# A change to a kernel

A Trainium2 kernel in raw Bass. Each change is traced through the code before it is run; then its result is given, and at the end why.

## The inputs

From the reference program:

~~~python
kernel_name = 'mk_cond_seq_d2_seqx_r8_97dd11'
~~~

The reference program's inputs, by name, type and shape:

~~~text
x: float32 [16, 128, 144]
cond_1152: float32 [16, 144]
L0_cond_W_qkv: float32 [144, 432]
L0_cond_b_qkv: float32 [432]
L0_cond_W_proj: float32 [144, 144]
L0_cond_b_proj: float32 [144]
L0_cond_W_fc1: float32 [144, 576]
L0_cond_b_fc1: float32 [576]
L0_cond_W_fc2: float32 [576, 144]
L0_cond_b_fc2: float32 [144]
L0_cond_W_ada: float32 [144, 864]
L0_cond_b_ada: float32 [864]
L1_cond_P: float32 [144, 64]
L1_cond_W: float32 [2016, 144]
L1_cond_b: float32 [2016]
~~~

## The kernel

This version passes the check below. Parts that the changes do not touch are left out, as marked.

~~~python
from contextlib import ExitStack
from math import factorial
import concourse.bass as bass
from concourse import mybir
ALU = mybir.AluOpType
ACT = mybir.ActivationFunctionType
AX = mybir.AxisListType
F32 = mybir.dt.float32
BF16 = mybir.dt.bfloat16
I32 = mybir.dt.int32
class Links:
    def __init__(self, eng, sem, apart=None):
        self.eng, self.sem, self.base, self.n, self.apart = eng, sem, 0, 0, apart
    def link(self, ins):
        self.n += 1
        ins.then_inc(self.sem, 1)
        wait(self.eng, self.sem, self.base + self.n, self.apart)
    def mark(self, ins):
        self.n += 1
        ins.then_inc(self.sem, 1)
        return self.n
    def need(self, mark):
        wait(self.eng, self.sem, self.base + mark, self.apart)
    def paired(self, body, per, first, loop_first, loop_last, last):
        for b in range(first, loop_first):
            body(b, b % 2)
        with self.eng.Fori(loop_first // 2, (loop_last + 1) // 2) as i:
# ... lines 28 to 33 left out
        self.n += per * (loop_last - loop_first + 1)
        for b in range(loop_last + 1, last + 1):
            body(b, b % 2)
def wait(eng, sem, value, apart=None):
    if isinstance(value, int) and value <= 0:
        return
    eng.wait_ge(sem, value)
    if apart is not None and not isinstance(value, int):
        eng.sem_inc(apart, 1)
def adaln_block_then_rotation(nc, x, cond, W_qkv, b_qkv, W_proj, b_proj, W_fc1, b_fc1, W_fc2, b_fc2,
                              W_ada, b_ada, P, W, bvec, gates_dram, out):
    B, L, C = x.shape
    H = 16
    D = C // H
    FF = W_fc1.shape[1]
    RD = P.shape[1]
    NSK = W.shape[0]
    EPS = 1e-6
    SCALE = float(D) ** -0.5
    C1, C2 = 128, C - 128
    K2 = C2 + 1
    SL = 64
    NP6 = 6 * D
    NC = B // 2
    FK = FF // 128
    FR = FF - 128 * FK
    WP = 126
    WK = NSK // WP
    QB = RD // B
    N_ID, N_ALL, N_FILL = 8, 11, 21
    SQ = 4
    DEG = 12
    THETA = 1.58
    XSQ = 12
    assert B >= DEG + SQ and L == 128 and NSK == RD * (RD - 1) // 2 and WP * WK == NSK and B % 2 == 0
    with ExitStack() as ctx:
        def sb(name, shape, dt=F32):
            return ctx.enter_context(nc.sbuf_tensor(name, shape, dt))
        def sem(name):
            return ctx.enter_context(nc.semaphore(name))
        bank = [ctx.enter_context(nc.psum_tensor(f"bank{i}", [128, 512], F32)) for i in range(8)]
# ... lines 75 to 116 left out
        QT = [[sb(f"QT{p}{n}", [128, H // 4, 128], BF16) for n in range(2)] for p in range(2)]
        KT = [[sb(f"KT{p}{n}", [128, 2, H // 4, 128], BF16) for n in range(2)] for p in range(2)]
        v144 = sb("v144", [128, C])
        V = [sb(f"V{p}", [128, H, 32]) for p in range(2)]
        nmax = sb("nmax", [128, 2, 8])
        nmr = sb("nmr", [128, 2, 8])
        NM = sb("NM", [128, 2, SL], BF16)
        NMT = sb("NMT", [128, 128], BF16)
        E = sb("E", [128, 4, 4, 128])
        Osb = sb("Osb", [128, 512])
        rsum = sb("rsum", [128, 128])
        ON = sb("ON", [128, 4, 128])
# ... lines 129 to 134 left out
        UT = sb("UT", [128, C])
        U1, U2 = sb("U1", [C1, RD]), sb("U2", [C2, RD])
        ET = sb("ET", [RD, 2, RD])
        PT = sb("PT", [RD, C])
        Z = sb("Z", [128, 3 * RD])
# ... lines 140 to 173 left out
        (s_xn, s_xnT, s_hT, s_qkv, s_qk32, s_v144, s_V, s_hi, s_rest, s_mid, s_lo, s_QKp, s_QKT, s_S, s_max, s_nm,
         s_nmT, s_NMT, s_ST, s_E, s_pv, s_on, s_proj, s_x1, s_st1) = (
            sem(n) for n in ("s_xn", "s_xnT", "s_hT", "s_qkv", "s_qk32", "s_v144", "s_V", "s_hi", "s_rest", "s_mid", "s_lo",
                             "s_QKp", "s_QKT", "s_S", "s_max", "s_nm", "s_nmT", "s_NMT", "s_ST", "s_E", "s_pv",
                             "s_on", "s_proj", "s_x1", "s_st1"))
        s_zm, s_sel, s_Grow, s_Gstep, s_root, s_Brow, s_Bstep, s_O, s_sums, s_rsum, s_div, s_pr = (
            sem(n) for n in ("s_zm", "s_sel", "s_Grow", "s_Gstep", "s_root", "s_Brow", "s_Bstep", "s_O", "s_sums", "s_rsum", "s_div", "s_pr"))
        s_diag, s_dred, s_usc, s_ETp, s_ET, s_UTp, s_UT, s_Up, s_U, s_Mp, s_M = (
            sem(n) for n in ("s_diag", "s_dred", "s_usc", "s_ETp", "s_ET", "s_UTp", "s_UT", "s_Up", "s_U", "s_Mp", "s_M"))
# ... lines 183 to 185 left out
        def slot(h):
            g, p = h // 2, h % 2
            return g, p, 2 * (g // 4) + p, g % 4
        def head(q, i):
            return 2 * (4 * (q // 2) + i) + q % 2
        def within(b, first, last):
            return not isinstance(b, int) or first <= b <= last
        def normalizing(b):
            return within(b, -2, B - 3)
        def prepares(b):
            return within(b, -1, B - 2)
        def scoring(b):
            return within(b, 0, B - 1)
        def weighing(b):
            return within(b, 1, B)
        def closing(b):
            return within(b, 2, B + 1)
        ATTENTION = (-2, 2, DEG - 1, B + 1)
        MLP = (-1, 4, B - 3, B + 2)
        def only(b, step):
            return isinstance(b, int) and b == step
        def term(b):
            return within(b, 2, DEG)
        def squaring(b):
            return isinstance(b, int) and DEG + 2 <= b < DEG + 2 + SQ
        def parts_of(stack, first, n, step):
            slots = stack[:, :, 0:NP6].rearrange("p h (s d) -> p h s d", d=D)
            return slots[:, :, first:first + (n - 1) * step + 1:step, :]
        PLACES = (((0, 3, 1), (3, 2, 2), (4, 1, 1)), ((2, 3, 1), (0, 2, 5), (1, 1, 1)))
        def heads_of(t, which):
            return t[:, which, :].rearrange("p (h a d) -> p h a d", h=H, a=1)
# ... lines 217 to 247 left out
            def store(b):
                wait(sp, m_out, b + 1)
                sp.dma_start(out[bass.ds(b, 1), :, :].rearrange("a t c -> t (a c)"),
                             x_all[:, bass.ds(b, 1), :].rearrange("p a c -> p (a c)")).then_inc(s_out, 16)
# ... lines 252 to 256 left out
        def _(pool):
# ... lines 258 to 260 left out
            def make(ins, done):
                made[done] = made.get(done, 0) + 1
                ins.then_inc(done, 1)
                pool.wait_ge(done, made[done])
            def diagonal(t, own=slice(0, 128)):
                size = t.shape[1]
                make(nc.gpsimd.affine_select(out=t, in_=zeros[own, 0:size], compare_op=ALU.not_equal, fill=1.0,
                                             base=0, pattern=[[-1, size]], channel_multiplier=1), k_id)
            def below_diagonal(t, own, fill):
                make(nc.gpsimd.affine_select(out=t, in_=zeros[own, 0:RD], compare_op=ALU.is_ge, fill=fill,
                                             base=0, pattern=[[1, RD]], channel_multiplier=-1), k_id)
# ... lines 272 to 295 left out
            assert made[k_all] == N_ALL
            def inverse_roots(first, last, seen, n, done):
                wait(pool, seen, n, s_apart[0])
                var = mv[:, first:last, 1:2].rearrange("p b a -> p (b a)")
                link(nc.gpsimd.tensor_scalar(rstd[:, first:last], var, EPS, None, ALU.add))
                nc.gpsimd.tensor_tensor(rstd[:, first:last], rstd[:, first:last], mhalf[:, first:last],
                                        ALU.pow).then_inc(done, 1)
            inverse_roots(0, B, s_var1, 1, s_rstd1)
            def rest(b, which, stack):
                wait(pool, s_hi, 2 * b + 1 + which, s_apart[0])
                wait(pool, s_lo, 2 * b, s_apart[0])
                nc.gpsimd.tensor_tensor(heads_of(res, which), heads_of(qk32, which),
                                        parts_of(stack, PLACES[which][0][0], 1, 1), ALU.subtract).then_inc(s_rest, 1)
            def low(b, which, stack):
                wait(pool, s_mid, 2 * b + 1 + which, s_apart[0])
                nc.gpsimd.tensor_tensor(parts_of(stack, *PLACES[which][2]), heads_of(res, which),
                                        parts_of(stack, PLACES[which][1][0], 1, 1), ALU.subtract).then_inc(s_lo, 1)
            def selector(k, n):
                wait(pool, s_Brow, k - 3, s_apart[0])
                nc.gpsimd.tensor_copy(sel[:, n, :], ident[:, bass.ds(k, 1)].to_broadcast([128, 128])).then_inc(s_sel, 1)
            def square_root(k):
                wait(pool, s_Gstep, k + 1, s_apart[0])
                at = bass.ds(k, 1)
                link(nc.gpsimd.tensor_tensor(root[:, at], rec[:, at], mhalf[:, 0:1], ALU.pow))
                nc.gpsimd.tensor_tensor(nroot2[:, at], root[:, at], mtwo[:, :], ALU.mult).then_inc(s_root, 1)
            def masked_column(k):
                wait(pool, s_Bstep, k, s_apart[0])
                nc.gpsimd.tensor_tensor(zm[:, :], Z[:, bass.ds(k + 2 * RD, 1)], negmask[:, bass.ds(k, 1)],
                                        ALU.mult).then_inc(s_zm, 1)
            def coefficient(b):
                nc.gpsimd.tensor_tensor(ckI[:, :], ident[:, :], coef[:, bass.ds(b - 2, 1)].to_broadcast([128, 128]),
                                        ALU.mult).then_inc(s_ck, 1)
            def spread_values(b, parity):
                wait(pool, s_v144, b + 1, s_apart[0])
                wait(pool, s_pv, 4 * b - 4, s_apart[0])
                nc.gpsimd.tensor_copy(V[parity][:, :, 0:D], v144[:, :].rearrange("p (h d) -> p h d", h=H)).then_inc(s_V, 1)
            def added(b):
                wait(pool, s_pr, b + 2, s_apart[0])
                xb = x_all[:, bass.ds(b, 1), :].rearrange("p a c -> p (a c)")
                nc.gpsimd.tensor_tensor(xb, xb, tmp[:, :], ALU.add).then_inc(s_x1, 1)
            def scales_of_U():
                pool.wait_ge(s_Bstep, RD)
                nc.gpsimd.tensor_tensor(dG[:, :], Z[:, 0:RD], eye2[:, :], ALU.mult).then_inc(s_diag, 1)
                nc.gpsimd.tensor_tensor(dB[:, :], Z[:, 2 * RD:3 * RD], eye2[:, :], ALU.mult).then_inc(s_diag, 1)
                pool.wait_ge(s_dred, 2)
                link(nc.gpsimd.tensor_tensor(usc[:, 2:3], usc[:, 0:1], mhalf[:, 0:1], ALU.pow))
                link(nc.gpsimd.tensor_scalar(usc[:, 3:4], usc[:, 1:2], 0.0, -2.0, ALU.is_ge, ALU.mult))
                nc.gpsimd.tensor_scalar(usc[:, 0:1], usc[:, 3:4], 1.0, usc[:, 2:3], ALU.add, ALU.mult).then_inc(s_usc, 1)
            def attention(b, parity):
                for q in range(4):
                    if q == 1 and only(b, B):
                        scales_of_U()
                        inverse_roots(0, B - 2, s_var2, 1, s_rstd2)
                    if q == 3 and closing(b):
                        added(b - 2)
                    if scoring(b):
                        square_root(QB * b + q)
                        masked_column(QB * b + q)
                    if q == 0 and term(b):
                        coefficient(b)
                    if q == 0 and prepares(b):
                        rest(b + 1, 0, qs)
                        rest(b + 1, 1, ks)
                    if q == 1 and prepares(b):
                        low(b + 1, 0, qs)
                        low(b + 1, 1, ks)
                    if scoring(b) and not (isinstance(b, int) and b == B - 1 and q > 0):
                        selector(QB * b + q + 3, (q + 3) % 4)
                    if q == 0 and scoring(b):
                        spread_values(b, parity)
            for k in range(3):
                selector(k, k)
            lk.paired(attention, QB, *ATTENTION)
            inverse_roots(B - 2, B, s_var2, 2, s_rstd2)
        @block.scalar
        def _(act):
            lk = Links(act, o_act)
            link = lk.link
            act.dma_start(wada1[:, :], W_ada[0:C1, :]).then_inc(s_lda, 16)
            act.dma_start(wada2[0:C2, :], W_ada[C1:C, :]).then_inc(s_lda, 16)
            act.dma_start(wada2[C2:K2, :], b_ada.rearrange("(a n) -> a n", a=1)).then_inc(s_lda, 16)
            for p in range(2):
                act.dma_start(p1[:, p, :], P[0:C1, :]).then_inc(s_ldP, 16)
                act.dma_start(p2[:, p, :], P[C1:C, :]).then_inc(s_ldP, 16)
            act.dma_start(wqkv1[:, :], W_qkv[0:C1, :]).then_inc(s_ldq, 16)
            act.wait_ge(k_pad, 1)
            act.dma_start(wqkv2[0:C2, :], W_qkv[C1:C, :]).then_inc(s_ldq, 16)
            act.dma_start(wqkv2[C2:K2, :], b_qkv.rearrange("(a n) -> a n", a=1)).then_inc(s_ldq, 16)
            act.wait_ge(s_ldc, 16)
            nc.scalar.activation(sexp[:, :], cond_sb[:, :], ACT.Exp, scale=-1.0).then_inc(s_sil, 1)
            act.wait_ge(k_all, 6)
            nc.scalar.activation(headsel[:, :, :, :].rearrange("p a g t -> p (a g) t"),
                                 hs[:, :, :].rearrange("p a (g t) -> p (a g) t", t=1).to_broadcast([128, 16, 128]),
                                 ACT.Copy).then_inc(k_head, 1)
            for n in range(4):
                wait(act, s_wTp, n + 1)
                nc.scalar.activation(wskT1[:, 504 * n:504 * n + 504], bank[2 * (n % 2)][:, 0:504], ACT.Copy).then_inc(s_wTd1, 1)
            def evacuated(M, bk, seen, n, done):
                act.wait_ge(seen, n)
                nc.scalar.activation(M[:, :, :].rearrange("p c n -> p (c n)"), bank[bk][:, :], ACT.Copy).then_inc(done, 1)
            def generator_entries(first, last):
                for n in range(first, last):
                    wait(act, s_vP, n + 1)
                    nc.scalar.activation(v[:, 1 + 504 * n:505 + 504 * n], bank[5 - 2 * (n % 2)][0:B, 0:504],
                                         ACT.Copy).then_inc(s_v, 1)
            def modulated(b, tp, done, free, freed, row, src):
                wait(act, tp, b + 1)
                wait(act, free, freed)
                for t, m, n in ((hT1[:, :], mod1, C1), (hT2[0:C2, :], mod2, C2)):
                    nc.scalar.activation(t, src[0:n, (0 if n == C1 else 128):(128 if n == C1 else 256)], ACT.Identity,
                                         bias=m[:, row, bass.ds(b, 1)], scale=m[:, row + 1, bass.ds(b, 1)]).then_inc(done, 1)
            def attention(b, parity):
                if weighing(b):
                    act.wait_ge(s_nmT, b)
                    wait(act, s_ST, 4 * b - 4)
                    nc.scalar.activation(NMT[:, :], bank[0][:, 256:320].bitcast(BF16), ACT.Copy).then_inc(s_NMT, 1)
                if prepares(b):
                    wait(act, s_qkv, b + 2)
                    wait(act, s_rest, 2 * b + 2)
                    nc.scalar.activation(qk32[:, 0, :], bank[1][:, 0:C], ACT.Copy, scale=SCALE).then_inc(s_qk32, 1)
                    nc.scalar.activation(qk32[:, 1, :], bank[1][:, C:2 * C], ACT.Copy).then_inc(s_qk32, 1)
                if scoring(b):
                    stacks_transposed(b, parity, 1)
                if prepares(b):
                    wait(act, s_QKp, 2 * b + 2)
                    wait(act, s_qk32, 2 * b + 4)
                    for which, stack in enumerate((qs, ks)):
                        place = PLACES[which][0]
                        nc.scalar.activation(parts_of(stack, *place), heads_of(qk32, which).to_broadcast([128, H, place[1], D]),
                                             ACT.Copy).then_inc(s_hi, 1)
                if only(b, -1):
                    generator_entries(3, 4)
                if closing(b):
                    act.wait_ge(s_pv, 4 * b - 4)
                    nc.scalar.activation(Osb[:, :], bank[5][:, :], ACT.Copy).then_inc(s_O, 1)
                if weighing(b):
                    exponentials(b - 1, 0)
                if prepares(b):
                    for which, stack in enumerate((qs, ks)):
                        place = PLACES[which][1]
                        wait(act, s_rest, 2 * b + 3 + which)
                        nc.scalar.activation(parts_of(stack, *place), heads_of(res, which).to_broadcast([128, H, place[1], D]),
                                             ACT.Copy).then_inc(s_mid, 1)
                if weighing(b):
                    exponentials(b - 1, 1)
                if squaring(b):
                    evacuated(Xm, 0, s_Xp, b - DEG - 1, s_X)
                    evacuated(Ym, 2, s_Xp, b - DEG - 1, s_Y)
                if only(b, B + 1):
                    modulated(0, m_xnT, m_hT, m_fc1, 0, 2, bank[0])
                if prepares(b):
                    wait(act, s_V, b + 1)
                    nc.scalar.activation(v144[:, :], bank[1][:, 2 * C:3 * C], ACT.Copy).then_inc(s_v144, 1)
                    stacks_transposed(b + 1, 1 - parity, 0)
                if term(b):
                    evacuated(Ym, 0, s_typ, b - 1, s_Y)
                if only(b, DEG + 1):
                    evacuated(Xm, 0, s_typ, DEG, s_X)
                if weighing(b):
                    exponentials(b - 1, 2)
                if normalizing(b):
                    modulated(b + 2, s_xnT, s_hT, s_qkv, b + 2, 0, bank[0])
                if weighing(b):
                    exponentials(b - 1, 3)
            def exponentials(b, q):
                act.wait_ge(s_ST, 4 * b + q + 1)
                wait(act, s_sums, b)
                nc.scalar.activation(E[:, q, :, :].rearrange("p i t -> p (i t)"), bank[4][:, :],
                                     ACT.Exp).then_inc(s_E, 1)
            def stacks_transposed(b, parity, n):
                wait(act, s_QKp, 2 * b + n + 1)
                wait(act, s_ST, 4 * b - 6 + 2 * n)
                nc.scalar.activation(QT[parity][n][:, :, :].rearrange("p g t -> p (g t)"),
                                     bank[2][:, 0:256].bitcast(BF16), ACT.Copy).then_inc(s_QKT, 1)
                for p in range(2):
                    own = slice(64 * p, 64 * p + 64)
                    nc.scalar.activation(KT[parity][n][own, p, :, :].rearrange("p g t -> p (g t)"),
                                         bank[2][own, 256:512].bitcast(BF16), ACT.Copy).then_inc(s_QKT, 1)
            act.wait_ge(s_mod, 4)
            act.wait_ge(k_all, N_ALL)
            act.wait_ge(k_fill, N_FILL)
            generator_entries(0, 3)
            lk.paired(attention, 0, *ATTENTION)
            def gelu(b, parity):
                wait(act, m_fc1, b + 1)
                wait(act, m_fc2, b - 1)
                nc.scalar.activation(gT[parity][:, 0:FK, :].rearrange("p k t -> p (k t)"), bank[1][:, :],
                                     ACT.Gelu_apprx_tanh).then_inc(m_gT, 1)
                nc.scalar.activation(gT[parity][0:FR, FK, :], bank[2][0:FR, 0:128], ACT.Gelu_apprx_tanh).then_inc(m_gT, 1)
            def mlp(b, parity):
                if within(b, 0, B - 1):
                    gelu(b, parity)
                if within(b, 0, B - 2):
                    modulated(b + 1, m_xnT, m_hT, m_fc1, b + 1, 2, bank[0])
            lk.paired(mlp, 0, *MLP)
        @block.vector
        def _(dve):
            lk = Links(dve, o_dve)
            link = lk.link
            TT, TS, STT = nc.vector.tensor_tensor, nc.vector.tensor_scalar, nc.vector.scalar_tensor_tensor
            def flat(t):
                return t[:, :, :].rearrange("p c n -> p (c n)")
            def fill(t, value):
                nc.vector.memset(t, value).then_inc(k_fill, 1)
            fill(wskT2[:, :], 0.0)
            fill(wproj[:, :, :], 0.0)
            fill(sT2[:, :], 1.0)
            fill(mhalf[:, :], -0.5)
            fill(mtwo[:, :], -2.0)
            fill(v[:, 0:1], 0.0)
            fill(ones[:, :], 1.0)
            fill(A0[:, :, :], 0.0)
            for p in range(2):
                fill(halves[64 * p:64 * p + 64, 0:128], 0.0)
            fill(hs[:, :, :], 0.0)
            fill(hT2[:, :], 1.0)
            fill(qs[:, :, :], 0.0)
            fill(ks[:, :, :], 0.0)
            fill(NM[:, :, :], 0.0)
            for p in range(2):
                fill(V[p][:, :, :], 0.0)
                fill(gT[p][:, FK, :], 1.0)
            fill(sumsel[:, :, :], 1.0)
            fill(sumrow[:, :, :], 0.0)
            for k in range(DEG - 1):
                lk.mark(nc.vector.memset(coef[:, k:k + 1], 1.0 / factorial(DEG - 2 - k)))
            for i in range(XSQ):
                lk.mark(nc.vector.memset(limit[:, i:i + 1], 2 * (THETA * 2 ** (SQ + i)) ** 2))
                lk.mark(nc.vector.memset(halving[:, i:i + 1], 0.5 ** (i + 1)))
            dve.wait_ge(k_fill, N_FILL)
            for p in range(2):
                lk.mark(nc.vector.memset(V[p][:, :, D:D + 1], 1.0))
                lk.mark(nc.vector.memset(halves[64 * p:64 * p + 64, 64 * p:64 * p + 64], 1.0))
            link(nc.vector.memset(sumsel[:, :, 0:4], 0.0))
            for q in range(4):
                ins = nc.vector.memset(sumsel[:, q, q:q + 1], 1.0)
            link(ins)
            dve.wait_ge(k_id, N_ID)
            dve.wait_ge(s_Gp, 1)
            nc.vector.tensor_copy(Z[:, 0:RD], bank[7][:, 0:RD]).then_inc(s_Z, 1)
            nc.vector.tensor_copy(Z[:, 2 * RD:3 * RD], bank[7][:, RD:2 * RD]).then_inc(s_Z, 1)
            nc.vector.tensor_copy(Z[:, RD:2 * RD], eye2[:, :]).then_inc(s_Z, 1)
            nc.vector.tensor_copy(PT[:, :], bank[7][0:RD, 2 * RD:2 * RD + C]).then_inc(s_Z, 1)
            dve.wait_ge(s_sil, 1)
            link(TS(sexp[:, :], sexp[:, :], 1.0, None, ALU.add))
            link(nc.vector.reciprocal(sexp[:, :], sexp[:, :]))
            TT(sil[:, :], cond_sb[:, :], sexp[:, :], ALU.mult).then_inc(s_sil, 1)
            dve.wait_ge(s_sTp, 1)
            dve.wait_ge(k_id, N_ID)
            nc.vector.tensor_copy(sT1[:, :], bank[6][0:C1, 0:B]).then_inc(s_sT, 1)
            nc.vector.tensor_copy(sT2[0:C2, :], bank[6][0:C2, B:2 * B]).then_inc(s_sT, 1)
            for n in range(4):
                wait(dve, s_wTp, n + 1)
                nc.vector.tensor_copy(wskT2[0:C2, 504 * n:504 * n + 504],
                                      bank[1 + 2 * (n % 2)][0:C2, 0:504]).then_inc(s_wTd2, 1)
                dve.wait_ge(s_ldx[n], 16)
                for b in range(4 * n, 4 * n + 4):
                    ins = nc.vector.bn_stats(stats[:, b, :], x_all[:, b, :])
            link(ins)
            for b in range(B):
                ins = nc.vector.bn_aggr(mv[:, b, :], stats[:, b, :])
            ins.then_inc(s_var1, 1)
# ... lines 558 to 566 left out
            def triangles():
                dve.wait_ge(s_LP, 1)
                TT(A0[:, :, 0:RD - 1].rearrange("p c i -> p i c"),
                   bank[4][:, 0:(RD - 1) * NC].rearrange("p (i c) -> p i c", c=NC),
                   lower[:, 0:RD - 1].rearrange("p (i a) -> p i a", a=1).to_broadcast([128, RD - 1, NC]),
                   ALU.mult).then_inc(s_L, 1)
            def generator():
                dve.wait_ge(s_LTp, 1)
                link(TT(flat(Bm), flat(A0), bank[6][:, :], ALU.subtract))
                link(TT(flat(A0), flat(Bm), flat(Bm), ALU.mult))
                nc.vector.tensor_reduce(rowsq[:, :], A0[:, :, :], AX.X, ALU.add).then_inc(s_rsq, 1)
# ... lines 578 to 581 left out
                def each(t):
                    return t[:, :].rearrange("p (a i) -> p a i", a=1).to_broadcast([128, NC, XSQ])
# ... lines 584 to 593 left out
            def any_over():
                dve.wait_ge(s_anyp, 1)
                link(nc.vector.tensor_reduce(nsc[0:32, 0:1], bank[6][0:32, NC:2 * NC], AX.X, ALU.add))
                nc.vector.tensor_copy(flag[0:1, 0:1], nsc[0:1, 0:1]).then_inc(s_flag, 1)
                dve.wait_ge(s_flag, 1)
                dve.sem_inc(s_pr, 1)
# ... lines 600 to 622 left out
            def normalized(b, free, done):
                wait(dve, free, b)
                TS(xn[:, :], x_all[:, bass.ds(b, 1), :].rearrange("p a c -> p (a c)"),
                   mv[:, bass.ds(b, 1), 0:1].rearrange("p a c -> p (a c)"), rstd[:, bass.ds(b, 1)],
                   ALU.subtract, ALU.mult).then_inc(done, 1)
# ... lines 628 to 657 left out
            def gated(b):
                dve.wait_ge(s_proj, b + 1)
                TT(tmp[:, :], bank[6][:, 0:C],
                   gates[:, bass.ds(b, 1), 0:C].rearrange("p a c -> p (a c)"), ALU.mult).then_inc(s_pr, 1)
            def statistics(b):
                dve.wait_ge(s_x1, b + 1)
                nc.vector.bn_stats(stats[:, bass.ds(b, 1), :].rearrange("p a c -> p (a c)"),
                                   x_all[:, bass.ds(b, 1), :].rearrange("p a c -> p (a c)")).then_inc(s_st1, 1)
            def reciprocal_sums(b):
                dve.wait_ge(s_sums, b + 1)
                nc.vector.reciprocal(rsum[:, :], bank[6][:, 0:128]).then_inc(s_rsum, 1)
            def divided(b):
                dve.wait_ge(s_O, b + 1)
                dve.wait_ge(s_div, b + 1)
                TT(ON[:, :, :].rearrange("p q t -> p (q t)"), Osb[:, :], bank[6][:, :], ALU.mult).then_inc(s_on, 1)
            def variances(first, last):
                dve.wait_ge(s_st1, last)
                for b in range(first, last):
                    ins = nc.vector.bn_aggr(mv[:, b, :], stats[:, b, :])
                ins.then_inc(s_var2, 1)
            def transposed_E():
                dve.wait_ge(s_ETp, 1)
                for p in range(2):
                    nc.vector.tensor_copy(ET[:, p, :], bank[1][0:RD, 512 - RD:512]).then_inc(s_ET, 1)
                dve.wait_ge(s_diag, 2)
                nc.vector.tensor_reduce(usc[:, 0:1], dG[:, :], AX.X, ALU.add).then_inc(s_dred, 1)
                nc.vector.tensor_reduce(usc[:, 1:2], dB[:, :], AX.X, ALU.add).then_inc(s_dred, 1)
            def scaled_UT():
                dve.wait_ge(s_UTp, 1)
                dve.wait_ge(s_usc, 1)
                TS(UT[:, :], bank[1][:, 0:C], usc[:, 0:1], None, ALU.mult).then_inc(s_UT, 1)
            def U_copied():
                dve.wait_ge(s_Up, 1)
                nc.vector.tensor_copy(U1[:, :], bank[1][:, 0:RD]).then_inc(s_U, 1)
                nc.vector.tensor_copy(U2[:, :], bank[1][0:C2, RD:2 * RD]).then_inc(s_U, 1)
            def attention(b, parity):
                for q in range(4):
                    if scoring(b):
                        dve.wait_ge(s_S, 4 * b + q + 1)
                        nc.vector.tensor_reduce(nmax[:, q % 2, 4 * (q // 2):4 * (q // 2) + 4],
                                                bank[3][:, :].rearrange("p (i m) -> p i m", i=4),
                                                AX.X, ALU.max, negate=True).then_inc(s_max, 1)
                    if q == 3 and closing(b):
                        gated(b - 2)
                    if q == 3 and scoring(b):
                        maxima_parts(b)
                    if scoring(b) or q == 0 and within(b, 0, B):
                        eliminations(QB * b + q, scoring(b), not (isinstance(b, int) and QB * b + q == 0))
                    if q == 0 and closing(b):
                        reciprocal_sums(b - 2)
                    if q == 1 and closing(b):
                        divided(b - 2)
                    if q == 2 and normalizing(b):
                        normalized(b + 2, s_xnT, s_xn)
                    if q == 3 and closing(b):
                        statistics(b - 2)
                    if q == 0 and only(b, B):
# ... lines 715 to 735 left out
            def maxima_parts(b):
                dve.wait_ge(s_max, 4 * b + 4)
                wait(dve, s_nmT, b)
                parts = NM[:, :, 0:24].rearrange("p s (g r) -> p s g r", r=3)
                link(nc.vector.tensor_copy(parts[:, :, :, 0], nmax[:, :, :]))
                link(TT(nmr[:, :, :], nmax[:, :, :], parts[:, :, :, 0], ALU.subtract))
                link(nc.vector.tensor_copy(parts[:, :, :, 1], nmr[:, :, :]))
                TT(parts[:, :, :, 2], nmr[:, :, :], parts[:, :, :, 1], ALU.subtract).then_inc(s_nm, 1)
# ... lines 744 to 746 left out
            def products_evacuated(p):
                dve.wait_ge(s_Mp, p + 1)
                for n in range(3):
                    cnt = 3 if n < 2 else 2
                    dst = M_all[:, :, :].rearrange("d (c b) n -> d c b n", b=2)[:, 3 * n:3 * n + cnt, p, :]
                    nc.vector.tensor_copy(dst, bank[5 + n][0:RD, 0:cnt * C].rearrange(
                        "d (c n) -> d c n", c=cnt)).then_inc(s_M, 1)
# ... lines 754 to 782 left out
        def _(pe):
# ... lines 784 to 787 left out
            def twice(t):
                return t.rearrange("p a n -> p (a n)")
# ... lines 790 to 810 left out
                    cols = slice(col * C + c0, col * C + c0 + n)
                    dst = bank[6][0:n, o + B * kind:o + B * kind + B]
                    mm(dst, wada1[:, cols], sT1[:, :], start=True, stop=False)
                    mm(dst, wada2[:, cols], sT2[0:K2, :], start=False, stop=True)
            for n, col in enumerate((2, 5)):
                dst = bank[6][0:B, 128 + C * n:128 + C * n + C]
                mm(dst, sT1[:, :], wada1[:, col * C:col * C + C], start=True, stop=False)
                ins = mm(dst, sT2[0:K2, :], wada2[:, col * C:col * C + C], start=False, stop=True)
            ins.then_inc(s_adaP, 1)
            def generator_entries(first, last):
                for n in range(first, last):
                    wait(pe, s_v, n - 1)
                    dst = bank[5 - 2 * (n % 2)][0:B, 0:504]
                    mm(dst, sT1[:, :], wskT1[:, 504 * n:504 * n + 504], start=True, stop=False)
                    mm(dst, sT2[:, :], wskT2[:, 504 * n:504 * n + 504], start=False, stop=True).then_inc(s_vP, 1)
            def both(c):
                for p in range(2):
                    yield slice(64 * p, 64 * p + 64), slice(RD * c, RD * c + RD)
            def product(bk, lhs, rhs):
                for c in range(NC):
                    for own, cols in both(c):
                        ins = mm(bank[bk][own, cols], lhs[own, c, :], rhs[own, c, :], start=True, stop=True)
                return ins
            def windows(first, last):
                for i in range(first, last):
                    at = (RD - 1) * i - i * (i - 1) // 2 - i
                    for p in range(2):
                        ins = mm(bank[4][64 * p:64 * p + RD, NC * i:NC * i + NC], v[:, at:at + RD],
                                 ident[0:B, p:B:2], start=True, stop=True)
                if last == RD - 1:
                    ins.then_inc(s_LP, 1)
            def matrices_T(M, bk, done):
                for c in range(NC):
                    for own, cols in both(c):
                        ins = mm(bank[bk][own, cols], M[own, c, :], eye2[own, :], start=True, stop=True)
                ins.then_inc(done, 1)
            def horner(b):
                pe.wait_ge(s_ck, b - 1)
                pe.wait_ge(s_Y, b - 1)
                wait(pe, s_NMT, b)
                mm(bank[0][:, :], ckI[:, :], eye8[:, :, :].rearrange("p c n -> p (c n)"), start=True, stop=False)
                for c in range(NC):
                    for own, cols in both(c):
                        ins = mm(bank[0][own, cols], Bm[own, c, :], Ym[own, c, :], start=False, stop=(c == NC - 1))
                ins.then_inc(s_typ, 1)
            def squared(b):
                pe.wait_ge(s_X, b - DEG - 1)
                pe.wait_ge(s_Y, b - 2)
                wait(pe, s_NMT, min(b, B))
                wait(pe, s_QKT, min(6 * b + 6, 6 * B))
                product(0, Ym, Xm)
                product(2, Xm, Ym).then_inc(s_Xp, 1)
            def transposed(b, src_ready, done, free, freed):
                wait(pe, src_ready, b + 1)
                wait(pe, free, freed)
                pe.transpose(bank[0][:, 0:128], xn[:, 0:C1], ident[:, :])
                pe.transpose(bank[0][0:C2, 128:256], xn[:, C1:C], ident[:, :]).then_inc(done, 1)
            def qkv(b):
                pe.wait_ge(s_hT, 2 * b + 2)
                wait(pe, s_qk32, 2 * b)
                wait(pe, s_v144, b)
                mm(bank[1][:, 0:3 * C], hT1[:, :], wqkv1[:, :], start=True, stop=False)
                mm(bank[1][:, 0:3 * C], hT2[:, :], wqkv2[:, :], start=False, stop=True).then_inc(s_qkv, 1)
            def stacks_T(b, n):
                wait(pe, s_lo, 2 * b + 2)
                wait(pe, s_QKT, 6 * b + 3 * n)
                for which, stack in enumerate((qs, ks)):
                    for g in range(4):
                        h = 2 * (4 * n + g)
                        at = 256 * which + 64 * g
                        ins = pe.transpose(bank[2][:, at:at + 64].bitcast(BF16),
                                           stack[:, h:h + 2, :].rearrange("p h s -> p (h s)"), identb[:, :])
                ins.then_inc(s_QKp, 1)
            def scores(q, b, parity):
                wait(pe, s_QKT, 6 * b + (2, 3, 5, 6)[q])
                wait(pe, s_max, 4 * b + q)
                for i in range(4):
                    ins = mm(bank[3][:, 128 * i:128 * i + 128], QT[parity][q // 2][:, i, :],
                             KT[parity][q // 2][:, q % 2, i, :], start=True, stop=True)
                ins.then_inc(s_S, 1)
            def scores_T(q, b, parity):
                wait(pe, s_NMT, b + 1)
                wait(pe, s_E, 4 * b + q)
                for i in range(4):
                    dst = bank[4][:, 128 * i:128 * i + 128]
                    mm(dst, KT[parity][q // 2][:, q % 2, i, :], QT[parity][q // 2][:, i, :], start=True, stop=False)
                    ins = mm(dst, headsel[:, q % 2, 4 * (q // 2) + i, :], NMT[:, :], start=False, stop=True)
                ins.then_inc(s_ST, 1)
            def values(q, b, parity):
                wait(pe, s_E, 4 * b + q + 1)
                if q == 0:
                    wait(pe, s_O, b)
                    pe.wait_ge(s_V, b + 1)
                for i in range(4):
                    own, cols = slice(32 * i, 32 * i + 32), slice(128 * q, 128 * q + 128)
                    ins = mm(bank[5][own, cols], V[parity][:, head(q, i), :], E[:, q, i, :], start=True, stop=True)
                ins.then_inc(s_pv, 1)
            def sums(b):
                wait(pe, s_pr, b + 1)
                for q in range(4):
                    for i in range(4):
                        own = slice(32 * i, 32 * i + 32)
                        ins = mm(bank[6][own, 0:128], sumsel[:, q, :], E[:, q, i, :],
                                 start=(q == 0), stop=(q == 3))
                ins.then_inc(s_sums, 1)
            def division(b):
                pe.wait_ge(s_rsum, b + 1)
                for q in range(4):
                    ins = mm(bank[6][:, 128 * q:128 * q + 128], sumrow[:, q, :], rsum[:, :], start=True, stop=True)
                ins.then_inc(s_div, 1)
            def G_row(k, n):
                pe.wait_ge(s_sel, k + 1)
                wait(pe, s_Gstep, k)
                wait(pe, s_Bstep, k - 1)
                mm(bank[7][:, 0:2 * RD], sel[:, n, :], Z[:, 0:2 * RD], start=True, stop=True).then_inc(s_Grow, 1)
            def B_row(k, n):
                wait(pe, s_Bstep, k)
                mm(bank[7][:, 2 * RD:3 * RD], sel[:, n, :], Z[:, 2 * RD:3 * RD], start=True, stop=True).then_inc(s_Brow, 1)
            def projection(b):
                pe.wait_ge(s_on, b + 1)
                for q in range(4):
                    ins = mm(bank[6][:, 0:C], ON[:, q, :], wproj[:, q, :], start=(q == 0), stop=(q == 3))
                ins.then_inc(s_proj, 1)
            def more_squarings():
                pe.wait_ge(s_flag, 1)
                pe.wait_ge(s_X, 1 + SQ)
                pe.wait_ge(s_Y, DEG + SQ)
                pe.wait_ge(s_E, 4 * B)
                pe.wait_ge(s_O, B)
                asked = pe.value_load(flag[0:1, 0:1])
                with pe.If(asked > 0):
                    pe.sem_inc(s_xs, 1)
                    with pe.Fori(0, XSQ) as i:
                        wait(pe, s_xs, i + 1, s_apart[1])
                        for c in range(NC):
                            for own, cols in both(c):
                                mm(bank[4][own, cols], Ym[own, c, :], Xm[own, c, :], start=True, stop=True)
                                ins = mm(bank[5][own, cols], Xm[own, c, :], Ym[own, c, :], start=True, stop=True)
                        ins.then_inc(s_xsp, 1)
            def attention(b, parity):
                for q in range(4):
                    if scoring(b):
                        scores(q, b, parity)
                    k = QB * b + q
                    if q == 0:
                        if weighing(b):
                            pe.wait_ge(s_nm, b)
                            wait(pe, s_NMT, b - 1)
                            wait(pe, s_hT, min(2 * b + 4, 2 * B) if isinstance(b, int) else 2 * b + 4)
                            pe.transpose(bank[0][:, 256:320].bitcast(BF16), NM[:, :, :].rearrange("p s n -> p (s n)"),
                                         identb[:, :]).then_inc(s_nmT, 1)
                        if prepares(b):
                            qkv(b + 1)
                        if scoring(b):
                            stacks_T(b, 1)
                        if only(b, 1):
                            pe.wait_ge(s_L, 1)
                            pe.wait_ge(s_gsb, 1)
                            matrices_T(A0, 6, s_LTp)
                    if scoring(b):
                        G_row(k, q)
                    if (scoring(b) or q == 0 and within(b, 0, B)) and not (isinstance(b, int) and k == 0):
                        B_row(k - 1, (q + 3) % 4)
                    if q == 0 and closing(b):
                        values(3, b - 2, parity)
                        sums(b - 2)
                    if q == 2 and prepares(b):
                        if squaring(b):
                            pe.wait_ge(s_Y, b - 1)
                        stacks_T(b + 1, 0)
                    if q == 3 and normalizing(b):
                        wait(pe, s_NMT, b)
                        if term(b):
                            pe.wait_ge(s_Y, b)
                        if only(b, DEG + 1):
                            pe.wait_ge(s_X, 1)
                        transposed(b + 2, s_xn, s_xnT, s_hT, 2 * b + 4)
                    if q and weighing(b):
                        values(q - 1, b - 1, 1 - parity)
                    if q == 1 and only(b, B + 1):
                        squared(b)
                    if q == 1 and closing(b):
                        division(b - 2)
                    if weighing(b):
                        scores_T(q, b - 1, 1 - parity)
                    if q == 0 and only(b, B):
                        pe.wait_ge(s_Bstep, RD)
                        pe.wait_ge(s_v144, B)
                        pe.transpose(bank[1][0:RD, 512 - RD:512], Z[0:RD, RD:2 * RD], ident[0:RD, 0:RD]).then_inc(s_ETp, 1)
                    if q == 1 and only(b, B):
                        pe.wait_ge(s_ET, 2)
                        mm(bank[1][:, 0:C], twice(ET[:, :, :]), PT[:, :], start=True, stop=True).then_inc(s_UTp, 1)
                    if q == 2 and only(b, B + 1):
                        pe.wait_ge(s_X, 1 + SQ)
                        transposed(0, m_xn, m_xnT, m_hT, 0)
                    if q == 2 and closing(b):
                        projection(b - 2)
                    if q == 2 and only(b, B + 1):
                        more_squarings()
                    if q == 2 and only(b, B):
                        pe.wait_ge(s_UT, 1)
                        pe.transpose(bank[1][:, 0:RD], UT[0:RD, 0:C1], ident[0:RD, 0:RD])
                        pe.transpose(bank[1][0:C2, RD:2 * RD], UT[0:RD, C1:C], ident[0:RD, 0:RD]).then_inc(s_Up, 1)
                    if only(b, -1) and q == 0:
                        generator_entries(3, 4)
                    if only(b, -1) and q < 2:
                        pe.wait_ge(s_v, 3 + q)
                        windows(16 * q, 16 * q + 16)
                    if only(b, 0):
                        windows(32 + 8 * q, min(40 + 8 * q, RD - 1))
                    if q == 1 and term(b):
                        horner(b)
                    if q == 1 and only(b, DEG + 1):
                        pe.wait_ge(s_Y, DEG)
                        pe.wait_ge(s_NMT, b)
                        matrices_T(Ym, 0, s_typ)
                    if q == 1 and squaring(b) and b < B + 1:
                        squared(b)
                    if q == 1 and only(b, 1):
                        pe.wait_ge(s_rsq, 1)
                        mm(bank[6][:, 0:NC], halves[:, :], rowsq[:, :], start=True, stop=True).then_inc(s_frp, 1)
                    if q == 3 and only(b, 1):
                        pe.wait_ge(s_Bs, 1)
                        mm(bank[6][0:32, NC:2 * NC], ones[:, :], over[:, :, 0], start=True, stop=True).then_inc(s_anyp, 1)
                        pe.wait_ge(s_ldp, 16 * 17)
            pe.wait_ge(s_wTd1, 4)
            pe.wait_ge(s_wTd2, 4)
            pe.wait_ge(s_ldb, 16)
            generator_entries(0, 3)
            pe.wait_ge(s_ldq, 48)
            pe.wait_ge(k_all, N_ALL)
            pe.wait_ge(k_more, 1)
            pe.wait_ge(k_head, 1)
            pe.wait_ge(s_Z, 4)
            paired(pe, attention, *ATTENTION)
            def products(p):
                if p == 0:
                    pe.wait_ge(s_R, 1)
                    pe.wait_ge(s_pr, B + 1)
                else:
                    pe.wait_ge(s_M, 3)
                own = slice(64 * p, 64 * p + 64)
                for c in range(NC):
                    ins = mm(bank[5 + c // 3][0:RD, C * (c % 3):C * (c % 3) + C], Xm[own, c, :], UT[own, :],
                             start=True, stop=True)
                ins.then_inc(s_Mp, 1)
            def fc1(b):
                wait(pe, m_hT, 2 * b + 2)
                wait(pe, m_gT, 2 * b)
                for k in range(FK + 1):
                    n = 128 if k < FK else FR
                    dst = bank[1][:, 128 * k:128 * k + 128] if k < FK else bank[2][0:FR, 0:128]
                    mm(dst, wfc1a[:, 128 * k:128 * k + n], hT1[:, :], start=True, stop=False)
                    ins = mm(dst, wfc1b[:, 128 * k:128 * k + n], hT2[:, :], start=False, stop=True)
                ins.then_inc(m_fc1, 1)
            def fc2(b, parity):
                wait(pe, m_gT, 2 * b + 2)
                wait(pe, m_x2, b)
                for k in range(FK):
                    mm(bank[3][:, 0:C], gT[parity][:, k, :], wfc2a[:, k, :], start=(k == 0), stop=False)
                mm(bank[3][:, 0:C], gT[parity][0:FR + 1, FK, :], wfc2b[:, :], start=False, stop=True).then_inc(m_fc2, 1)
            def x2_T(b, parity):
                wait(pe, m_x2, b + 1)
                wait(pe, m_xT, 2 * b)
                pe.transpose(bank[4][:, 0:128], x2[parity][:, 0:C1], ident[:, :])
                pe.transpose(bank[4][0:C2, 128:256], x2[parity][:, C1:C], ident[:, :]).then_inc(m_x2T, 1)
            def projected(b):
                wait(pe, m_xT, 2 * b + 2)
                wait(pe, m_zT, b)
                mm(bank[5][0:RD, 0:128], U1[:, :], xT1[:, :], start=True, stop=False)
                mm(bank[5][0:RD, 0:128], U2[:, :], xT2[:, :], start=False, stop=True).then_inc(m_z, 1)
            def rotated(b):
                wait(pe, m_zT, b + 1)
                wait(pe, m_out, b)
                mm(bank[6][:, 0:C], zT[:, :], M_all[:, bass.ds(b, 1), :].rearrange("p a c -> p (a c)"),
                   start=True, stop=True).then_inc(m_rot, 1)
            def mlp(b, parity):
                if within(b, 0, B - 1):
                    fc1(b)
                if within(b, 0, B - 2):
                    transposed(b + 1, m_xn, m_xnT, m_hT, 2 * b + 2)
                if within(b, 3, B + 2):
                    rotated(b - 3)
# ... lines 1094 to 1106 left out
def paired(eng, body, *steps):
    Links(eng, None).paired(body, 0, *steps)
_INS = ["x", "cond_1152", "L0_cond_W_qkv", "L0_cond_b_qkv", "L0_cond_W_proj", "L0_cond_b_proj", "L0_cond_W_fc1",
        "L0_cond_b_fc1", "L0_cond_W_fc2", "L0_cond_b_fc2", "L0_cond_W_ada", "L0_cond_b_ada", "L1_cond_P", "L1_cond_W",
        "L1_cond_b"]
def kernel(**inputs):
# ... lines 1113 to 1118 left out
    for name in _INS:
        a = _np.ascontiguousarray(inputs[name])
        arrays[f"in_{name}_dram"] = a
        args.append(nc.dram_tensor(f"in_{name}_dram", a.shape, _mybir.dt.from_np(a.dtype), kind="ExternalInput").ap())
    B, L, C = inputs["x"].shape
    args.append(nc.dram_tensor("gates_dram", (B, 2 * C), _mybir.dt.float32, kind="Internal").ap())
    args.append(nc.dram_tensor("out_dram", (B, L, C), _mybir.dt.float32, kind="ExternalOutput").ap())
# ... lines 1126 to 1129 left out
~~~

## The check

Each version is built for the chip and then run in the instruction-level simulator with its race detector on. The run must end, and the outputs must be finite and agree with the reference within bounds. A version can fail by a data race, a semaphore race, a deadlock, NaN or inf, wrong values, a read of memory that it has not written, or a refusal by the build. The simulator fills memory that was never written with NaN and refuses most reads of bytes that still belong to an earlier tile.

## Change 1, to the kernel above

~~~diff
--- before.py
+++ after.py
@@ -905,14 +905,15 @@
                     own, cols = slice(32 * i, 32 * i + 32), slice(128 * q, 128 * q + 128)
                     ins = mm(bank[5][own, cols], V[parity][:, head(q, i), :], E[:, q, i, :], start=True, stop=True)
                 ins.then_inc(s_pv, 1)
-            def sums(b):
+            def sums(b, first, last):
                 wait(pe, s_pr, b + 1)
-                for q in range(4):
+                for q in range(first, last):
                     for i in range(4):
                         own = slice(32 * i, 32 * i + 32)
                         ins = mm(bank[6][own, 0:128], sumsel[:, q, :], E[:, q, i, :],
                                  start=(q == 0), stop=(q == 3))
-                ins.then_inc(s_sums, 1)
+                if last == 4:
+                    ins.then_inc(s_sums, 1)
             def division(b):
                 pe.wait_ge(s_rsum, b + 1)
                 for q in range(4):
@@ -961,19 +962,20 @@
                                          identb[:, :]).then_inc(s_nmT, 1)
                         if prepares(b):
                             qkv(b + 1)
+                    if scoring(b):
+                        G_row(k, q)
+                    if q == 0:
                         if scoring(b):
                             stacks_T(b, 1)
                         if only(b, 1):
                             pe.wait_ge(s_L, 1)
                             pe.wait_ge(s_gsb, 1)
                             matrices_T(A0, 6, s_LTp)
-                    if scoring(b):
-                        G_row(k, q)
                     if (scoring(b) or q == 0 and within(b, 0, B)) and not (isinstance(b, int) and k == 0):
                         B_row(k - 1, (q + 3) % 4)
                     if q == 0 and closing(b):
                         values(3, b - 2, parity)
-                        sums(b - 2)
+                        sums(b - 2, 3, 4)
                     if q == 2 and prepares(b):
                         if squaring(b):
                             pe.wait_ge(s_Y, b - 1)
@@ -993,6 +995,8 @@
                         division(b - 2)
                     if weighing(b):
                         scores_T(q, b - 1, 1 - parity)
+                    if q == 3 and weighing(b):
+                        sums(b - 1, 0, 3)
                     if q == 0 and only(b, B):
                         pe.wait_ge(s_Bstep, RD)
                         pe.wait_ge(s_v144, B)
~~~

### Trace

1. The hunks in order:
   - `sums(b)` becomes `sums(b, first, last)`. It touches bank[6][:, 0:128], waits on `s_pr`, and increments `s_sums` only when `last == 4`.
   - `G_row(k, q)` moves ahead of `stacks_T(b, 1)` and `matrices_T(A0, 6, s_LTp)` at q = 0 (banks 7, 2, 6).
   - The closing call becomes `sums(b - 2, 3, 4)`.
   - A new `sums(b - 1, 0, 3)` is issued at q == 3 when `weighing(b)`, after `scores_T(3, b - 1)`.

2. Sizes: `QB * b + q` is used with four q per step, so QB = 4. SQ = 4 and DEG = 12 require B >= 16, and `x_all` statistics run for n in 0..3 over `4 * n` to `4 * n + 4`, so B = 16. RD = 64, NC = 8. The steps of `ATTENTION = (-2, 2, 11, 17)` run -2..1 as Python integers, 2..11 in the device loop, and 12..17 as integers.

3. Does each part of a split sum run once? For batch 0, parts q = 0..2 are issued at step 1 and part q = 3 at step 2. For batch 15, they are issued at steps 16 and 17. `weighing` covers 1..16 and `closing` covers 2..17, so every batch gets both parts. `s_sums` still rises once per batch.

4. Are the E slices ready? `values(2, b - 1)` at q = 3 waits `s_E >= 4(b-1)+3`, covering slices 0..2. Slice 3 is read after `values(3, b - 2)` waits for 4(b-2)+4. The overwrite in `exponentials` waits `s_sums >= b`, given only by the second part. This closes.

5. Is bank 6 free in a middle step, say 5? `sums(4, 0, 3)` waits `s_pr >= 5`. `any_over` gives 1 and `gated(0..3)` give 4, the last being `gated(3)` of the same step, which waits `s_proj >= 4` from `projection(3)` at q = 2. `scores(3, 5)` is also issued earlier, so DVE's `s_S` wait before `gated` can be met. The wait can be met, and it orders the new write behind DVE's read of bank 6.

6. Can the accumulation be kept open across steps? The Trainium skill's PSUM page says that a `first_mm` clears written bits over the bank in the quadrants written. From step 5 q = 3 to step 6 q = 0, the printed PE lines write banks 7, 3, 0, 1, 2, but not 6. The open group survives there.

7. The moved `G_row(4b, 0)` waits `s_sel >= 4b+1`, `s_Gstep >= 4b`, and `s_Bstep >= 4b-1`. Pool issues selector 4b at step b-1, q = 1. The elimination of index 4b-1 belongs to DVE step b-1; its body is left out. For b = 1 these are `s_sel >= 5` and `s_Gstep >= 4`. Nothing printed makes them depend on `stacks_T(b, 1)` or `matrices_T`, whose operands and banks 2 and 6 are separate from bank 7.

8. First trip of the new call: b = 1, q = 3. `weighing(1)` is true. `wait(pe, s_pr, b + 1)` with b = 0 is `pe.wait_ge(s_pr, 1)`; the value 1 is not skipped by `value <= 0`. Who gives the first `s_pr`?
   - `gated(0)` runs at DVE's step 2 and waits `s_proj >= 1`, from `projection(0)` at PE step 2.
   - `any_over` does `dve.sem_inc(s_pr, 1)`, after `dve.wait_ge(s_anyp, 1)` and the flag copy.

9. Who gives `s_anyp`? The PE line `mm(bank[6][0:32, NC:2 * NC], ones[:, :], over[:, :, 0], ...).then_inc(s_anyp, 1)`, under `if q == 3 and only(b, 1)`. In the body, that stands near the end of the q trip, after the new `sums(b - 1, 0, 3)`. PE meets the `s_pr` wait first, in its own instruction stream, and does not reach the matmul.

10. Could another increment open the wait? The counts agree with exactly one early increment: `added(0)` wants `s_pr >= 2` after `gated(0)`, and `products` wants B + 1 = 17 after sixteen `gated`. The placement of the `any_over` call is left out, but wherever it stands it needs `s_anyp`. The formerly first `sums(0)` came at step 2, after that matmul. The cycle is PE on s_pr, DVE on s_anyp, PE's later matmul.

11. Without that wait the matmul would also write columns 8..15 of quadrant 0 inside the open sum of batch 0, but the program never gets there.

12. The cycle is certain on every schedule and is met in step 1, before any output. The split sum and the `G_row` move otherwise close in the middle trips. The forecast is a deadlock: PE waits for `s_pr >= 1` ahead of the matmul that leads to it.

Verdict before the run: it deadlocks (chance of passing: 3 in 100).

### Result

The version deadlocked.

~~~text
DeadlockException: Deadlock detected!
simulate(): machine quiescent with 42 timeline(s) still parked — deadlock:
  core 0 I-1851: parked on SemWait { wait: SyncWait { sync_type: semaphore, id: 146, ant_name: Some("s_anyp"), wait_mode: sem_ge_imm, wait_value: Some(1), wait_reg: None }, receive_overhead_ns: 7 }
  core 0 I-304: parked on SemWait { wait: SyncWait { sync_type: semaphore, id: 192, ant_name: Some("s_Gstep"), wait_mode: sem_ge_reg, wait_value: None, wait_reg: Some("Pool_tmp_301") }, receive_overhead_ns: 8 }
  core 0 I-3690: parked on SemWait { wait: SyncWait { sync_type: semaphore, id: 200, ant_name: Some("s_pr"), wait_mode: sem_ge_imm, wait_value: Some(1), wait_reg: None }, receive_overhead_ns: 29 }
[cut]
~~~

## Trying a fix

Steps 8 to 10 found this fault. I-3690 is parked on `s_pr` with immediate 1, the wait of `sums(0, 0, 3)`; I-1851 is parked on `s_anyp` >= 1, the wait of `any_over`. Pool's I-304, on `s_Gstep`, follows from the halt. The rest is cut. The new call must stand behind the `s_anyp` matmul.

~~~diff
--- before.py
+++ after.py
@@ -996,6 +996,4 @@
                     if weighing(b):
                         scores_T(q, b - 1, 1 - parity)
-                    if q == 3 and weighing(b):
-                        sums(b - 1, 0, 3)
                     if q == 0 and only(b, B):
                         pe.wait_ge(s_Bstep, RD)
@@ -1038,4 +1036,6 @@
                         mm(bank[6][0:32, NC:2 * NC], ones[:, :], over[:, :, 0], start=True, stop=True).then_inc(s_anyp, 1)
                         pe.wait_ge(s_ldp, 16 * 17)
+                    if q == 3 and weighing(b):
+                        sums(b - 1, 0, 3)
             pe.wait_ge(s_wTd1, 4)
             pe.wait_ge(s_wTd2, 4)
~~~

PE now issues the `s_anyp` matmul first, so `any_over` can raise `s_pr`, and the sum opens bank 6 only after that read. In later steps `gated(b - 2)` needs `projection(b - 2)` at q = 2, already issued. No printed line writes bank 6 before the second part. The remaining risk is a left-out DVE wait ahead of `any_over` or `gated` that needs PE's next step; Pool's register wait suggests that DVE had got through elimination 7. Chance of passing: 90 in 100.

The patched version passed the check.

The run confirms that `sums(b - 1, 0, 3)`, issued behind the `s_anyp` matmul, ends and gives right values; the patched version was not run on a chip. The patch cures the fault and keeps both the split sum in step b and the moved `G_row`. Within the q = 3 trip only the block under `only(b, 1)` changes sides with the call. The forecast's remark on left-out DVE waits was a guess, marked as a risk. The `G_row` hunk was not tested alone.

## Why change 1 failed

The rule that decides comes from the code and the message: a wait never ends when every increment that could open it depends on an instruction later in the waiting stream. Before the change, `sums(0)` first ran in step 2, after the matmul of step 1. A chip would be harmed too, since the Trainium skill's page "Trainium Architecture — The Big Picture" has each engine run its own stream and meet others only through semaphores (not run).

The trace in hindsight. The forecast was right, for the right cause. Steps 8 to 10 decided it. Step 6 is false in one list: "write banks 7, 3, 0, 1, 2, but not 6" omits bank 5, which `values(3, b - 2, parity)` writes at q = 0. Its claim about bank 6 stands. Steps 7 and 10 touched left-out lines (the eliminations, the placement of `any_over`) and said so.

Step 11 named a second hazard, a `start=True` matmul on bank 6 inside the open sum of batch 0. The failing run never reached it. The patched version does not have it, because its first partial sum follows that matmul in step 1 and waits for `s_pr`. The failing run settles that no left-out increment opened `s_pr` early.

To carry over. When work that waits is moved earlier in its engine's stream, take its first trip and find who gives each semaphore value it waits for; check that enough increments to reach that value can come without an instruction later in the same stream, one-time setup work included.
